# A change to a kernel

A Trainium2 kernel in raw Bass. Each change is traced through the code before it is run; then its result is given, and at the end why.

## The inputs

From the reference program:

~~~python
kernel_name = 'mk_sandwich_d1_jaxref_r4_6e304d'
~~~

The reference program's inputs, by name, type and shape:

~~~text
L0_attn_x: float32 [8, 1024, 256]
L0_attn_norm_w: float32 [256]
L0_attn_in_proj_w: float32 [256, 1024]
L0_attn_conv_w: float32 [512, 1, 4]
L0_attn_conv_b: float32 [512]
L0_attn_A_log: float32 [512, 16]
L0_attn_D: float32 [512]
L0_attn_x_proj_w: float32 [512, 33]
L0_attn_dt_proj_w: float32 [1, 512]
L0_attn_dt_proj_b: float32 [512]
L0_attn_out_proj_w: float32 [512, 256]
L0_ffn_gate_weight: float32 [16, 256]
L0_ffn_e_bias: float32 [16]
L0_ffn_gate_proj: float32 [16, 128, 256]
L0_ffn_up_proj: float32 [16, 128, 256]
L0_ffn_down_proj: float32 [16, 256, 128]
~~~

## The kernel

This version passes the check below. Parts that the changes do not touch are left out, as marked.

~~~python
from contextlib import ExitStack
import numpy as np
import concourse.bass as bass
from concourse import mybir
F32 = mybir.dt.float32
I32 = mybir.dt.int32
ALU = mybir.AluOpType
ACT = mybir.ActivationFunctionType
AX = mybir.AxisListType
P = 128
BATCH, SEQ, DM = (8, 1024, 256)
DI, NS, TAPS = (512, 16, 4)
NE, NG, DE, TOPK, TOPG = (16, 4, 128, 4, 2)
CH = 512
TB = CH // P
KM = DM // P
MT = DI // P
HALVES = SEQ // CH
NC = BATCH * HALVES
SG = 4
CB = P // SG
NSIG = NS // SG
NBETA = P // CB
GPC = MT * NSIG
NGRP = NC * GPC
HIST = TAPS - 1
NH, NTH, NWD = (3, 4, 4)
DVE_CONV = (0, 1)
PE_CONV = (2, 3)
MOFF = 10
LATE2 = GPC - MOFF
# ... lines 32 to 34 left out
assert NSIG == 4 and NBETA == 4 and MT == 4 and NE == GPC and KM == 2 and TB == 4
# ... lines 36 to 39 left out
FREED_BY = dict(xT0='xT0', xT1='xT1', b0='tap0', b1='tap1', b2='raw2', b3='raw3', k2='tap2', k3='tap3', z0='z0', z1='z1', z2='z2', z3='z3', xp='xd', db='dt', r0='rev0', r1='rev1', x0='x2T0', x1='x2T1', rt='ex', ct='cmT')
# ... lines 41 to 58 left out
    def __init__(self, sem, names, first=None):
        self.sem, self.names, self.per, self.first = (sem, names, len(names), first or names)
        assert len(set(names)) == len(names) and set(names) == set(self.first)
    def at(self, c, name):
        return c * self.per + (self.names if c else self.first).index(name) + 1
def sandwich_kernel(nc, x, w_in, w_out, w_gu, w_dn, w_x, w_rt, cols, alog, ebias, consts, sel_dt, out):
    with ExitStack() as ctx:
        def sb(name, shape, dt=F32):
            return ctx.enter_context(nc.sbuf_tensor(name, shape, dt))
        def pb(name):
            return ctx.enter_context(nc.psum_tensor(name, [P, 512], F32))
        def sem(name):
            return ctx.enter_context(nc.semaphore(name))
        def scratch(name, shape):
            return nc.dram_tensor(name, shape, F32, kind='Internal').ap()
        dt_d = scratch('dt_d', (NC * DI, CH))
        dx_d = scratch('dx_d', (NC * DI, CH))
        bc_d = scratch('bc_d', (NC * 2 * NS, CH))
# ... lines 77 to 84 stand in the diff
        Wdn = sb('Wdn', [P, NWD, DM])
        Wx = sb('Wx', [P, MT, 2 * NS + 1])
# ... lines 87 to 96 stand in the diff
        norm_w = Cols[:, MT * (TAPS + 4):MT * (TAPS + 4) + KM]
        ident = Cst[:, 0:P]
# ... lines 99 to 105 stand in the diff
        rn = flat[:, 0:TB * DM].rearrange('p (b h) -> p b h', b=TB)
        xT = sb('xT', [P, KM, CH])
        R = flat[:, 0:8 * TB * NE].rearrange('p (k e) -> p k e', k=8)
        my = sb('my', [P, TB, DM])[:, :, :]
        xd_cm = sb('xd_cm', [64 + NE, CH])
        xd, cmT = (xd_cm[0:2 * NS + 1, :], xd_cm[64:64 + NE, :])
        XB = sb('XB', [P, MT, HIST + CH])
        dt = XB[:, :, HIST:HIST + CH]
        XC = sb('XC', [P, 2, MT, CH])
        SZ = sb('SZ', [P, 2, MT, CH])
# ... lines 116 to 122 left out
        dtr = sb('dtr', [P, 2, NBETA, CH])
        dxr = sb('dxr', [P, 2, NBETA, CH])
        Bb = sb('Bb', [P, NSIG, CH])
        Cb = sb('Cb', [P, NSIG, CH])
        hs = sb('hs', [P, NH, NBETA, CH])
        carry = sb('carry', [P, GPC * NBETA])
        x1 = sb('x1', [P, 2, TB, DM])
        x2T = sb('x2T', [P, 2, KM, CH])
# ... lines 131 to 137 left out
        th = sb('th', [P, NTH, CH])
        cmb = sb('cmb', [P, 2, CH])
# ... lines 140 to 143 left out
        Y, Gp, Up, FP = (pb('Y'), pb('Gp'), pb('Up'), pb('FP'))
        MY = [pb('MY0'), pb('MY1')]
        banks = [FP, Gp, Up, MY[0], MY[1]]
        n_dve = Steps(sem('n_dve'), rsqrt_names('r') + ['nb'])
        e_act = Steps(sem('e_act'), ['sum', 'nm', 'sq', 'var', 'xr'])
        f_act = Steps(sem('f_act'), ['xT0', 'xT1', 'raw0', 'tap0', 'raw1', 'tap1', 'raw2', 'tap2', 'raw3', 'tap3', 'z0', 'silu_x', 'xd', 'dt', 'z1', 'z2', 'z3'],
            ['xT0', 'xT1', 'raw0', 'tap0', 'raw1', 'tap1', 'raw2', 'raw3', 'tap2', 'tap3', 'silu_x', 'z0', 'xd', 'dt', 'z1', 'z2', 'z3'])
        s_gate = sem('s_gate')
# ... lines 152 to 157 stand in the diff
        m_g, m_u, m_d, m_th, m_v, m_w, m_a = (sem(k) for k in ('m_g', 'm_u', 'm_d', 'm_th', 'm_v', 'm_w', 'm_a'))
        z_act = Steps(sem('z_act'), ['my', 'nm', 'sq', 'var', 'zn'])
        z_dve = Steps(sem('z_dve'), rsqrt_names('r') + ['nb'])
        ld_w, ld_w2, w_act, w_dve = (sem(k) for k in ('ld_w', 'ld_w2', 'w_act', 'w_dve'))
        ld_xin = sem('ld_xin')
        ld_x = [sem(f'ld_x{k}') for k in range(2)]
        ld_dt = [sem(f'ld_dt{k}') for k in range(2)]
        ld_dx = [sem(f'ld_dx{k}') for k in range(4)]
        ld_B = [sem(f'ld_B{s}') for s in range(NSIG)]
        ld_C = [sem(f'ld_C{s}') for s in range(NSIG)]
        ld_cm = [sem(f'ld_cm{k}') for k in range(2)]
        ld_wd = [sem(f'ld_wd{k}') for k in range(NWD)]
        st_dt, st_dx, st_xd, st_cm = (sem(k) for k in ('st_dt', 'st_dx', 'st_xd', 'st_cm'))
        st_out = [sem(f'st_out{k}') for k in range(2)]
        dt_0, dx_0, st_dt0, st_dx0 = (sem(k) for k in ('dt_0', 'dx_0', 'st_dt0', 'st_dx0'))
        x1_sum, out_sum, z_add = (sem(k) for k in ('x1_sum', 'out_sum', 'z_add'))
        block = ctx.enter_context(nc.Block())
        early = [(Cst, consts), (Cols, cols), (Win, w_in), (A, alog), (Wx, w_x), (SelDt, sel_dt)]
        late = [(Wout, w_out), (Wrt, w_rt), (Ebias, ebias), (Wgu, w_gu)]
# ... lines 177 to 180 left out
        slots = {GPC + MOFF + q: [q] for q in range(NC * NE)}
        last = GPC * (NC - 1) + MOFF
        for G in range(last, last + NE):
# ... lines 184 to 188 left out
        def groups():
            for p in range(-2, NC + 2):
                for g in range(GPC):
                    yield (p, g, p * GPC + g)
        @block.sync
        def _(sp):
            def load_weights(lot, done):
                for t, src in lot:
                    sp.dma_start(t[tuple((slice(None) for _ in src.shape))], src).then_inc(done, 16)
            def load_xin(c):
                if c > 0:
                    sp.wait_ge(fp_full, filled(c - 3, 'xT1'))
# ... lines 201 to 222 stand in the diff
                sp.dma_start(dxr[:, M % 2, 2 * k:2 * k + 2, :].rearrange('p b t -> p (b t)'), src.unsqueeze(1).broadcast_to([CB, SG, 2 * CH])).then_inc(ld_dx[2 * (M % 2) + k], 16)
            def load_B(c, s):
                if s == 0:
                    sp.wait_ge(st_xd, 16 * (c + 1))
                if c > 0:
                    sp.wait_ge(s_u, c * GPC - NSIG + s + 1)
                src = bc_d.rearrange('(c k s g) t -> c k s g t', c=NC, k=2, s=NSIG)[c, 0, s]
                sp.dma_start(Bb[:, s, :], src.unsqueeze(0).broadcast_to([CB, SG, CH])).then_inc(ld_B[s], 16)
            def load_C(c, s):
                if c > 0:
                    sp.wait_ge(s_c, c * GPC - NSIG + s + 1)
                src = bc_d.rearrange('(c k s g) t -> c k s g t', c=NC, k=2, s=NSIG)[c, 1, s]
                sp.dma_start(Cb[:, s, :], src.unsqueeze(0).broadcast_to([CB, SG, CH])).then_inc(ld_C[s], 16)
# ... lines 236 to 238 left out
                if q >= 2:
                    sp.wait_ge(m_a, q - 1)
                sp.dma_start(cmb[:, q % 2, :], cm_d[q].partition_broadcast(P)).then_inc(ld_cm[q % 2], 16)
            def load_wd(q):
                if q >= NWD:
                    sp.wait_ge(m_d, q - NWD + 1)
                sp.dma_start(Wdn[:, q % NWD, :], w_dn[:, q % NE, :]).then_inc(ld_wd[q % NWD], 16)
            def first_part():
# ... lines 247 to 255 stand in the diff
                load_dt(0)
                load_B(0, 1)
                load_C(0, 0)
# ... lines 259 to 267 stand in the diff
            load_xin(0)
            load_weights(early, ld_w)
            for p, g, G in groups():
                c = p + 1
                for q in experts_at(G - 1):
                    load_cm(q)
                for q in experts_at(G):
                    load_wd(q)
                if p == -1 and g == 8:
                    first_part()
                if in_f(p) and p >= 0:
                    if g == 8:
                        sp.wait_ge(f_act.sem, f_act.at(c, 'xd'))
# ... lines 281 to 290 stand in the diff
                if 0 <= p < NC:
                    M = p * MT
                    if g in (4, 8):
                        load_dt(M + g // NSIG + 1)
                        load_dx(M + g // NSIG + 1, 0)
                        load_dx(M + g // NSIG + 1, 1)
                    if g in (0, 1):
                        load_C(p, g + 2)
# ... lines 299 to 323 left out
                    load_dt(p * MT + 1)
                    load_dx(p * MT + 1, 0)
                    load_dx(p * MT + 1, 1)
                if p == 0 and g == 2:
                    load_weights(late, ld_w2)
            for k in range(2):
                sp.wait_ge(st_out[k], 16 * (NC // 2))
            sp.wait_ge(out_sum, 16 * (NC - 1))
# ... lines 332 to 337 stand in the diff
                    p0, f0 = FILL_AT[k]
                    if f0 in P_FILLS:
                        pe.wait_ge(p_act.sem, p_act.at(p0 - 1, FREED_BY[f0]))
                    else:
                        pe.wait_ge(f_act.sem, f_act.at(p0 + (2 if f0 in E_FILLS else 1), FREED_BY[f0]))
            def e_turn(p, q):
                c = p + 2
                bank_free(p, f'xT{q}')
                if q == 0:
                    pe.wait_ge(e_act.sem, e_act.at(c, 'xr'))
                for b in range(TB):
                    mm = pe.transpose(bank(p, f'xT{q}')[:, b * P:(b + 1) * P], xin[:, b, q * P:(q + 1) * P], ident)
                mm.then_inc(fp_full, 1)
            def f_in(p, f):
                c = p + (2 if f in E_FILLS else 1)
                bank_free(p, f)
                if f == 'b0':
                    pe.wait_ge(f_act.sem, f_act.at(c, 'xT1'))
                    if c == 0:
                        pe.wait_ge(w_dve, 1)
                c0 = (int(f[1]) + (MT if f[0] == 'z' else 0)) * P
                for q in range(KM):
                    mm = pe.matmul(bank(p, f)[:, :], Win[:, q, c0:c0 + P], xT[:, q, :], start=q == 0, stop=q == KM - 1)
                mm.then_inc(fp_full, 1)
            def f_conv(p, m):
                c = p + 1
                bank_free(p, f'k{m}')
                pe.wait_ge(f_act.sem, f_act.at(c, f'raw{m}'))
                if m == PE_CONV[0] and c > 0:
                    pe.wait_ge(f_dve.sem, f_dve.at(c - 1, 'hist'))
                if m == PE_CONV[0] and c == 0:
                    pe.wait_ge(w_dve, 2)
                for k in range(TAPS):
                    mm = pe.matmul(bank(p, f'k{m}')[:, :], Kdiag[:, PE_CONV.index(m) * TAPS + k, :], XB[:, m, k:k + CH], start=k == 0, stop=k == TAPS - 1)
                mm.then_inc(fp_full, 1)
            def f_x(p):
                c = p + 1
                bank_free(p, 'xp')
                pe.wait_ge(f_act.sem, f_act.at(c, 'silu_x'))
                for m in range(MT):
                    mm = pe.matmul(bank(p, 'xp')[0:2 * NS + 1, :], Wx[:, m, :], XC[:, c % 2, m, :], start=m == 0, stop=m == MT - 1)
                mm.then_inc(fp_full, 1)
            def f_dt(p):
                c = p + 1
                bank_free(p, 'db')
                pe.wait_ge(f_act.sem, f_act.at(c, 'xd'))
                pe.matmul(bank(p, 'db')[:, :], SelDt[:, :], xd[:, :], start=True, stop=True).then_inc(fp_full, 1)
            def p_out(p, k):
                c = p - 1
                bank_free(p, f'r{k}')
                if k == 0:
                    pe.wait_ge(p_act.sem, p_act.at(c, 'xn1'))
                    pe.wait_ge(y_gate, (c + 1) * MT)
                for b in (2 * k, 2 * k + 1):
                    o = FP[:, (b % 2) * DM:(b % 2 + 1) * DM]
                    for m in range(MT):
                        pe.matmul(o, SZ[:, c % 2, m, b * P:(b + 1) * P], Wout[:, m, :], start=m == 0, stop=False)
                    mm = pe.matmul(o, ident, rn[:, b, :], start=False, stop=True)
                mm.then_inc(fp_full, 1)
            def p_turn(p, q):
# ... lines 398 to 401 left out
                for b in range(TB):
                    mm = pe.transpose(FP[:, b * P:(b + 1) * P], rn[:, b, q * P:(q + 1) * P], ident)
                mm.then_inc(fp_full, 1)
            def p_route(p):
# ... lines 406 to 408 left out
                for b in range(TB):
                    for q in range(KM):
                        mm = pe.matmul(FP[:, b * NE:(b + 1) * NE], x2T[:, c % 2, q, b * P:(b + 1) * P], Wrt[:, q, :], start=q == 0, stop=q == KM - 1)
                mm.then_inc(fp_full, 1)
            def p_comb(p):
# ... lines 414 to 416 left out
                for b in range(TB):
                    mm = pe.transpose(FP[0:NE, b * P:(b + 1) * P], comb[:, b * NE:(b + 1) * NE], ident)
                mm.then_inc(fp_full, 1)
            def gate(q):
                c, e = divmod(q, NE)
# ... lines 422 to 425 left out
                for k in range(KM):
                    mm = pe.matmul(Gp[:, :], Wgu[:, k, e, 0:DE], x2T[:, c % 2, k, :], start=k == 0, stop=k == KM - 1)
                mm.then_inc(m_g, 1)
            def up(q):
                c, e = divmod(q, NE)
                if q >= 1:
                    pe.wait_ge(m_w, q)
                for k in range(KM):
                    mm = pe.matmul(Up[:, :], Wgu[:, k, e, DE:2 * DE], x2T[:, c % 2, k, :], start=k == 0, stop=k == KM - 1)
                mm.then_inc(m_u, 1)
            def down(q):
                c, e = divmod(q, NE)
                pe.wait_ge(m_a, q + 1)
                pe.wait_ge(ld_wd[q % NWD], 16 * (q // NWD + 1))
                if e == 0 and c > 0:
                    pe.wait_ge(z_act.sem, z_act.at(c - 1, 'my'))
                for b in range(TB):
                    mm = pe.matmul(MY[b // 2][:, (b % 2) * DM:(b % 2 + 1) * DM], th[:, q % NTH, b * P:(b + 1) * P], Wdn[:, q % NWD, :], start=e == 0 and b % 2 == 0, stop=e == NE - 1 and b % 2 == 1)
                mm.then_inc(m_d, 1)
# ... lines 445 to 459 stand in the diff
                e_turn(-2, 1)
                f_in(-2, 'b0')
                f_in(-2, 'b1')
                f_in(-1, 'b2')
                f_in(-1, 'b3')
                f_conv(-1, 2)
                f_conv(-1, 3)
                f_in(-1, 'z0')
                f_x(-1)
                f_dt(-1)
                for m in range(1, MT):
                    f_in(-1, f'z{m}')
                e_turn(-1, 0)
                e_turn(-1, 1)
                f_in(-1, 'b0')
                f_in(-1, 'b1')
            first_part()
            for p, g, G in groups():
                if p < 0:
                    continue
                F, R_ = (in_f(p), in_p(p))
                now = experts_at(G)
                if p == 1 and g == 2:
                    pe.wait_ge(ld_w2, 16 * len(late))
                if 0 <= G - 2 < NGRP:
                    add_states(G - 2)
                if now:
                    gate(now[0])
                    up(now[0])
# ... lines 489 to 516 left out
                if len(now) == 2:
                    gate(now[1])
                    up(now[1])
        @block.scalar
        def _(act):
            def decay(h):
                G, beta = divmod(h, NBETA)
                M = G // NSIG
                if h % (NSIG * NBETA) == 0:
                    act.wait_ge(ld_dt[M % 2], 16 * (M // 2 + 1))
                if h >= 2:
                    act.wait_ge(s_h, h - 1)
                k = h % (GPC * NBETA)
                act.activation(dA[h % 2][:, :], dtr[:, M % 2, beta, :], ACT.Exp, scale=A[:, k:k + 1]).then_inc(s_dA, 1)
            def tanh(q):
# ... lines 532 to 534 left out
                act.activation(th[:, q % NTH, :], Gp[:, :], ACT.Tanh, scale=0.5).then_inc(m_th, 1)
# ... lines 536 to 539 left out
            def variance(v, sq):
                return act.activation(v, sq, ACT.Copy, scale=1.0 / DM, bias=LN_EPS)
            dx_half = [flat[:, (TB + b) * DM:(TB + b + 1) * DM] for b in range(TB)]
            xb_half = [XB[:, b // 2, HIST + b % 2 * DM:HIST + (b % 2 + 1) * DM] for b in range(TB)]
            def e_sums(c):
                act.wait_ge(ld_xin, 16 * (c + 1))
                for b in range(TB):
                    ins = act.activation(xin[:, b, :], xin[:, b, :], ACT.Copy, accum_out=e_s[:, b:b + 1])
# ... lines 548 to 554 stand in the diff
                squares(xin, n_sq[:, 0:TB], n_nm[:, c % 4, TB:2 * TB], dx_half).then_inc(e_act.sem, 1)
                act.wait_ge(e_act.sem, e_act.at(c, 'sq'))
                act.activation(n_v[:, 0:TB], n_sq[:, 0:TB], ACT.Copy, scale=(1.0 + RMS_EPS) / DM, bias=LN_EPS * RMS_EPS)
                variance(n_v[:, TB:2 * TB], n_sq[:, 0:TB]).then_inc(e_act.sem, 1)
            def e_norm(c):
                act.wait_ge(n_dve.sem, n_dve.at(c, 'nb'))
                for b in range(TB):
                    ins = act.activation(xin[:, b, :], xin[:, b, :], ACT.Identity, scale=n_rs[:, c % 4, b:b + 1], bias=n_nb[:, c % 4, b:b + 1])
                ins.then_inc(e_act.sem, 1)
            def e_xT(p, q):
                act.wait_ge(fp_full, filled(p, f'xT{q}'))
                act.activation(xT[:, q, :], bank(p, f'xT{q}')[:, :], ACT.Copy).then_inc(f_act.sem, 1)
            def f_b(p, m):
                c = p + (2 if m in DVE_CONV else 1)
# ... lines 569 to 575 stand in the diff
                        act.wait_ge(s_y, (c - 2) * GPC + m * NSIG + 1)
                    act.activation(XC[:, c % 2, m, :], bank(p, f'b{m}')[:, :], ACT.Identity, scale=conv_w[:, m, HIST:HIST + 1], bias=conv_b[:, m:m + 1]).then_inc(f_act.sem, 1)
            def f_tap(p, m):
                c = p + 1
                act.wait_ge(fp_full, filled(p, f'k{m}'))
                if c >= 2:
                    act.wait_ge(s_y, (c - 2) * GPC + m * NSIG + 1)
                act.activation(XC[:, c % 2, m, :], bank(p, f'k{m}')[:, :], ACT.Identity, bias=conv_b[:, m:m + 1]).then_inc(f_act.sem, 1)
            def f_z(p, m):
                c = p + 1
                act.wait_ge(fp_full, filled(p, f'z{m}'))
                act.activation(SZ[:, c % 2, m, :], bank(p, f'z{m}')[:, :], ACT.Copy).then_inc(f_act.sem, 1)
            def f_silu(p):
                c = p + 1
                act.wait_ge(f_dve.sem, f_dve.at(c, f'c{HIST - 1}{DVE_CONV[-1]}'))
                act.wait_ge(f_act.sem, f_act.at(c, f'tap{PE_CONV[-1]}'))
                act.activation(XC[:, c % 2, :, :], XC[:, c % 2, :, :], ACT.Silu).then_inc(f_act.sem, 1)
            def f_silu_z(p):
                c = p + 1
                act.wait_ge(f_act.sem, f_act.at(c, 'z3'))
                act.activation(SZ[:, c % 2, :, :], SZ[:, c % 2, :, :], ACT.Silu).then_inc(s_gate, 1)
            def f_xd(p):
# ... lines 598 to 600 left out
                    act.wait_ge(st_xd, 16 * c)
                act.activation(xd[:, :], bank(p, 'xp')[0:2 * NS + 1, :], ACT.Copy).then_inc(f_act.sem, 1)
            def f_softplus(p):
                c = p + 1
                act.wait_ge(fp_full, filled(p, 'db'))
                act.wait_ge(f_dve.sem, f_dve.at(c, 'hist'))
                for m in range(MT):
                    ins = act.activation(dt[:, m, :], bank(p, 'db')[:, :], ACT.Softplus, scale=dt_w[:, m:m + 1], bias=dt_b[:, m:m + 1])
# ... lines 609 to 614 stand in the diff
                act.activation(carry[:, k:k + NBETA], hs[:, G % NH, :, CH - 1], ACT.Copy).then_inc(s_keep, 1)
            def p_xn(p, k):
                c = p - 1
# ... lines 618 to 624 stand in the diff
            def p_rev(p, k):
                act.wait_ge(fp_full, filled(p, f'r{k}'))
                for b in (2 * k, 2 * k + 1):
                    ins = act.activation(rn[:, b, :], FP[:, b % 2 * DM:(b % 2 + 1) * DM], ACT.Copy, accum_out=p_s[:, b:b + 1])
                ins.then_inc(p_act.sem, 1)
            def p_squares(p, k):
                c = p - 1
                act.wait_ge(p_act.sem, p_act.at(c, f'rev{k}'))
                nm = n_nm[:, (p + 2) % 4, 2 * TB:3 * TB]
                act.activation(nm[:, 2 * k:2 * k + 2], p_s[:, 2 * k:2 * k + 2], ACT.Copy, scale=-1.0 / DM).then_inc(p_act.sem, 1)
# ... lines 635 to 647 left out
            def p_ro(p):
                c = p - 1
                act.wait_ge(n_dve.sem, n_dve.at(p + 2, 'nb'))
                for b in range(TB):
                    ins = act.activation(rn[:, b, :], rn[:, b, :], ACT.Identity, scale=n_rs[:, (p + 2) % 4, 2 * TB + b:2 * TB + b + 1], bias=n_nb[:, (p + 2) % 4, 2 * TB + b:2 * TB + b + 1])
                ins.then_inc(p_act.sem, 1)
            def p_x2(p):
                c = p - 1
                act.wait_ge(p_dve.sem, p_dve.at(c, 'Bnb'))
                for b in range(TB):
                    ins = act.activation(rn[:, b, :], x1[:, c % 2, b, :], ACT.Identity, scale=p_w[:, 1, b:b + 1], bias=p_nb[:, b:b + 1])
# ... lines 659 to 665 left out
            def p_sig(p):
                c = p - 1
                act.wait_ge(fp_full, filled(p, 'rt'))
                act.activation(R[:, 0, :], FP[:, 0:TB * NE], ACT.Exp, scale=-1.0).then_inc(p_act.sem, 1)
                act.wait_ge(p_act.sem, p_act.at(c, 'ex'))
                act.activation(R[:, 0, :], R[:, 0, :], ACT.Copy, bias=1.0).then_inc(p_act.sem, 1)
            def p_comb(p):
# ... lines 673 to 676 left out
                for b in range(TB):
                    ins = act.activation(comb[:, b * NE:(b + 1) * NE], picked[:, b, 0:NE], ACT.Copy, scale=R[:, 7, 2 * TB + b:2 * TB + b + 1])
                ins.then_inc(p_act.sem, 1)
            def p_cmT(p):
# ... lines 681 to 683 left out
                act.activation(cmT[:, :], FP[0:NE, :], ACT.Copy, scale=0.5).then_inc(p_act.sem, 1)
            def z_my(c):
                p = c + 2
                act.wait_ge(m_d, (c + 1) * NE)
                if c > 0:
                    act.wait_ge(out_sum, 16 * c)
                for b in range(TB):
                    ins = act.activation(my[:, b, :], MY[b // 2][:, b % 2 * DM:(b % 2 + 1) * DM], ACT.Copy, accum_out=z_s[:, 0, b:b + 1])
# ... lines 692 to 701 stand in the diff
                act.activation(nm, z_s[:, 0, :], ACT.Copy, scale=-1.0 / DM).then_inc(z_act.sem, 1)
                act.wait_ge(z_act.sem, z_act.at(c, 'nm'))
                squares(my, sq, nm, waste).then_inc(z_act.sem, 1)
                act.wait_ge(z_act.sem, z_act.at(c, 'sq'))
                variance(v, sq).then_inc(z_act.sem, 1)
            def z_norm(c):
                if c < NC - 2:
                    act.wait_ge(n_dve.sem, n_dve.at(c + 5, 'nb'))
# ... lines 710 to 713 left out
                for b in range(TB):
                    ins = act.activation(my[:, b, :], my[:, b, :], ACT.Identity, scale=rs[:, b:b + 1], bias=nb[:, b:b + 1])
                ins.then_inc(z_act.sem, 1)
            def first_part():
# ... lines 718 to 742 left out
                act.wait_ge(w_dve, 3)
# ... lines 744 to 748 left out
            for p, g, G in groups():
# ... lines 750 to 752 left out
                if 0 <= p < NC:
                    decay(G * NBETA + 2)
                    decay(G * NBETA + 3)
# ... lines 756 to 777 left out
                if g == 5 and 0 <= p - 3 < NC - 2:
                    z_norm(p - 3)
                if g == 12 and NC - 2 <= p - 2 < NC:
                    z_squares(p - 2)
                if 0 <= G + 1 < NGRP:
                    decay((G + 1) * NBETA)
                    decay((G + 1) * NBETA + 1)
                if experts_at(G):
# ... lines 786 to 791 stand in the diff
                if F and g in (0, 4):
                    f_b(p, 2 + g // 4)
                if F and g == 1:
                    f_tap(p, PE_CONV[0])
                if R_ and g in (0, 1):
                    p_xn(p, g)
                if 0 <= p + 2 < NC and g == 2:
                    e_sums(p + 2)
# ... lines 800 to 808 left out
                    f_silu(p)
                if F and g == 7:
                    f_xd(p)
                if R_ and g == 8:
                    p_x2T(p, 1)
                if in_e(p) and g == 8:
                    e_norm(p + 2)
                if F and g == 9:
# ... lines 817 to 822 stand in the diff
                    f_z(p, 2)
                if g == 11 and 0 <= p - 2 < NC:
                    z_my(p - 2)
                if g == 12 and NC - 2 <= p - 2 < NC:
                    z_norm(p - 2)
                if in_e(p) and g == 12:
                    e_xT(p, 0)
                if F and g == 13:
# ... lines 831 to 834 left out
        def _(pool):
            def weigh(q):
                pool.wait_ge(m_w, q + 1)
                pool.wait_ge(ld_cm[q % 2], 16 * (q // 2 + 1))
                pool.tensor_tensor(th[:, q % NTH, :], th[:, q % NTH, :], cmb[:, q % 2, :], ALU.mult).then_inc(m_a, 1)
# ... lines 840 to 843 left out
            def read_out(G):
                c, m, s = (G // GPC, G // NSIG % MT, G % NSIG)
                if m == 0:
                    pool.wait_ge(ld_C[s], 16 * (c + 1))
                if c % HALVES < HALVES - 1:
                    pool.wait_ge(s_keep, c // HALVES * GPC + G % GPC + 1)
                else:
                    pool.wait_ge(s_h, (G + 1) * NBETA)
                pool.tensor_tensor(hs[:, G % NH, :, :], hs[:, G % NH, :, :], Cb[:, s, :].unsqueeze(1).broadcast_to([P, NBETA, CH]), ALU.mult).then_inc(s_c, 1)
            for p, g, G in groups():
# ... lines 854 to 857 left out
                if 0 <= G < NGRP:
                    pool.wait_ge(s_u, G + 1)
                for q in experts_at(G - 2):
                    weigh(q)
                if 0 <= G - 1 < NGRP:
                    read_out(G - 1)
        @block.vector
        def _(dve):
            def prepare():
                dve.wait_ge(ld_w, 16 * len(early))
# ... lines 868 to 875 stand in the diff
                dve.memset(picked[:, :, NE:], 1e-20)
                dve.memset(XB[:, :, 0:HIST], 0.0).then_inc(w_dve, 1)
                dve.wait_ge(w_act, 1)
                dve.tensor_scalar(A[:, :], A[:, :], -1.0, None, ALU.mult).then_inc(w_dve, 1)
                dve.wait_ge(w_dve, 3)
            def newton(steps, c, tag, v, y, a):
                def done(name):
                    dve.wait_ge(steps.sem, steps.at(c, f'{tag}_{name}'))
                dve.tensor_scalar(y.bitcast(I32), v.bitcast(I32), -0.5, RSQRT_MAGIC, ALU.mult, ALU.add).then_inc(steps.sem, 1)
                done('guess')
                dve.scalar_tensor_tensor(out=a, in0=y, scalar=-RSQRT_K, in1=y, op0=ALU.mult, op1=ALU.mult).then_inc(steps.sem, 1)
                done('a0')
                dve.tensor_tensor(a, a, v, ALU.mult).then_inc(steps.sem, 1)
                done('t0')
                dve.scalar_tensor_tensor(out=a, in0=a, scalar=1.25 / RSQRT_K, in1=a, op0=ALU.add, op1=ALU.mult).then_inc(steps.sem, 1)
                done('q0')
                dve.scalar_tensor_tensor(out=y, in0=a, scalar=1.875, in1=y, op0=ALU.add, op1=ALU.mult).then_inc(steps.sem, 1)
                done('y0')
                dve.scalar_tensor_tensor(out=a, in0=y, scalar=-0.5, in1=y, op0=ALU.mult, op1=ALU.mult).then_inc(steps.sem, 1)
                done('a1')
                dve.tensor_tensor(a, a, v, ALU.mult).then_inc(steps.sem, 1)
                done('t1')
                dve.scalar_tensor_tensor(out=y, in0=a, scalar=1.5, in1=y, op0=ALU.add, op1=ALU.mult).then_inc(steps.sem, 1)
                done('y1')
            def norms(p):
# ... lines 901 to 910 left out
                dve.tensor_tensor(n_nb[:, i % 4, c0:c1], n_nm[:, i % 4, c0:c1], n_rs[:, i % 4, c0:c1], ALU.mult).then_inc(n_dve.sem, 1)
            def conv(p, m):
                c = p + 1
                dve.wait_ge(f_act.sem, f_act.at(c, f'tap{m}'))
                if m == DVE_CONV[0] and c > 0:
                    dve.wait_ge(f_dve.sem, f_dve.at(c - 1, 'hist'))
                xc = XC[:, c % 2, m, :]
                for k in range(HIST):
                    if k > 0:
                        dve.wait_ge(f_dve.sem, f_dve.at(c, f'c{k - 1}{m}'))
                    dve.scalar_tensor_tensor(out=xc, in0=XB[:, m, k:k + CH], scalar=conv_w[:, m, k:k + 1], in1=xc, op0=ALU.mult, op1=ALU.add).then_inc(f_dve.sem, 1)
            def keep_history(p):
# ... lines 923 to 925 left out
                if c % HALVES < HALVES - 1:
                    dve.tensor_scalar(XB[:, :, 0:HIST], XB[:, :, CH:CH + HIST], 1.0, None, ALU.mult).then_inc(f_dve.sem, 1)
                else:
                    dve.memset(XB[:, :, 0:HIST], 0.0).then_inc(f_dve.sem, 1)
            def f_dx(p):
                c = p + 1
                if c == 0:
                    dve.wait_ge(dt_0, 1)
                    dve.tensor_tensor(DX[:, 0, :], dt[:, 0, :], XC[:, 0, 0, :], ALU.mult).then_inc(dx_0, 1)
                dve.wait_ge(f_act.sem, f_act.at(c, 'dt'))
                if in_p(p):
                    dve.wait_ge(p_act.sem, p_act.at(p - 1, 'comb'))
                if c == 0:
                    dve.tensor_tensor(DX[:, 1:, :], dt[:, 1:, :], XC[:, 0, 1:, :], ALU.mult).then_inc(f_dve.sem, 1)
                else:
                    dve.tensor_tensor(DX[:, :, :], dt, XC[:, c % 2, :, :], ALU.mult).then_inc(f_dve.sem, 1)
            def inputs(G):
                c, M, s = (G // GPC, G // NSIG, G % NSIG)
                if s == 0:
                    for k in range(2):
                        dve.wait_ge(ld_dx[2 * (M % 2) + k], 16 * (M // 2 + 1))
                if M % MT == 0:
                    dve.wait_ge(ld_B[s], 16 * (c + 1))
                if G >= NH:
                    dve.wait_ge(s_y, G - NH + 1)
                dve.tensor_tensor(hs[:, G % NH, :, :], dxr[:, M % 2, :, :], Bb[:, s, :].unsqueeze(1).broadcast_to([P, NBETA, CH]), ALU.mult).then_inc(s_u, 1)
            def scan(G, beta):
                c, h = (G // GPC, G * NBETA + beta)
                k = G % GPC * NBETA + beta
                if beta == 0:
                    dve.wait_ge(s_u, G + 1)
                first = 0.0
                if c % HALVES:
                    if beta == 0:
                        dve.wait_ge(s_keep, c // HALVES * GPC + G % GPC + 1)
                    first = carry[:, k:k + 1]
                dve.wait_ge(s_dA, h + 1)
                hv = hs[:, G % NH, beta, :]
                dve.tensor_tensor_scan(hv, dA[h % 2][:, :], hv, first, ALU.mult, ALU.add).then_inc(s_h, 1)
            def y_out(G):
                c, m = (G // GPC, G // NSIG % MT)
# ... lines 967 to 969 left out
                dve.tensor_tensor(SZ[:, c % 2, m, :], Y[:, :], SZ[:, c % 2, m, :], ALU.mult).then_inc(y_gate, 1)
            def p_scale2(p):
# ... lines 972 to 974 left out
                dve.tensor_tensor(p_nb[:, :], n_nm[:, c % 4, TB:2 * TB], p_w[:, 1, :], ALU.mult).then_inc(p_dve.sem, 1)
            NGB = TB * NG
            den, score, sfc, tmp, eq, le, cs = (R[:, k, :] for k in range(7))
            q4 = sfc.rearrange('p (g e) -> p g e', e=NE // NG)
# ... lines 979 to 982 left out
            g_j = gv.unsqueeze(2).broadcast_to([P, TB, NG, NG])
            g_i = gv.unsqueeze(3).broadcast_to([P, TB, NG, NG])
            bg = before_g.rearrange('p (i j) -> p i j', i=NG).unsqueeze(1).broadcast_to([P, TB, NG, NG])
            over = flat[:, 5 * TB * NE:7 * TB * NE].rearrange('p (b i k j) -> p b i k j', b=TB, i=NG, k=2)
            gg, ge = (over[:, :, :, k, :] for k in range(2))
            t4 = tmp.rearrange('p (g e) -> p g e', e=NE // NG)
            per_b = lambda v: v.rearrange('p (b e) -> p b e', b=TB)
            wide = lambda v: v.unsqueeze(2).broadcast_to([P, TB, NE])
# ... lines 991 to 993 left out
            def route_groups(p):
# ... lines 995 to 1006 left out
                done('hs')
# ... lines 1008 to 1012 left out
                dve.tensor_tensor(ge, ge, bg, ALU.mult).then_inc(p_dve.sem, 1)
                done('gq')
                dve.tensor_reduce(gr, flat[:, 5 * TB * NE:7 * TB * NE].rearrange('p (g j) -> p g j', j=2 * NG), AX.X, ALU.add).then_inc(p_dve.sem, 1)
                done('gr')
                dve.scalar_tensor_tensor(out=t4, in0=gr.unsqueeze(2).broadcast_to([P, NGB, NE // NG]), scalar=float(TOPG), in1=q4, op0=ALU.is_lt, op1=ALU.mult).then_inc(p_dve.sem, 1)
            def route_experts(p):
# ... lines 1019 to 1030 left out
                dve.tensor_tensor_scan(cs, not_first, eq, 0.0, ALU.mult, ALU.add).then_inc(p_dve.sem, 1)
# ... lines 1032 to 1034 left out
                dve.tensor_tensor(eq, cs, eq, ALU.mult).then_inc(p_dve.sem, 1)
# ... lines 1036 to 1038 left out
                dve.scalar_tensor_tensor(out=chosen, in0=per_b(eq), scalar=1.0, in1=per_b(score), op0=ALU.add, op1=ALU.mult).then_inc(p_dve.sem, 1)
# ... lines 1040 to 1043 left out
            def expert_gate(q):
                dve.wait_ge(m_th, q + 1)
                dve.scalar_tensor_tensor(out=th[:, q % NTH, :], in0=th[:, q % NTH, :], scalar=1.0, in1=Gp[:, :], op0=ALU.add, op1=ALU.mult).then_inc(m_v, 1)
            def expert_up(q):
                dve.wait_ge(m_u, q + 1)
                dve.wait_ge(m_v, q + 1)
                dve.tensor_tensor(th[:, q % NTH, :], Up[:, :], th[:, q % NTH, :], ALU.mult).then_inc(m_w, 1)
            def z_scale(c):
# ... lines 1052 to 1054 left out
                dve.tensor_tensor(z_nb[:, :], z_s[:, 2, :], z_w[:, 1, :], ALU.mult).then_inc(z_dve.sem, 1)
# ... lines 1056 to 1062 left out
            for p, g, G in groups():
# ... lines 1064 to 1081 left out
                if g != 9 and G % NSIG == 1 and 0 <= G - 2 < NGRP:
                    y_out(G - 2)
                if F and g in (2, 3):
                    conv(p, g - 2)
# ... lines 1086 to 1096 left out
                if g == 9 and 0 <= G - 2 < NGRP:
# ... lines 1098 to 1106 left out
                if 0 <= G + 1 < NGRP:
                    inputs(G + 1)
def kernel(**inputs):
    import concourse.bacc as bacc
    from concourse.bass_utils import run_bass_kernel_spmd
    g = {k.removeprefix('L0_'): np.asarray(v) for k, v in inputs.items()}
    tiles = lambda a: np.ascontiguousarray(a.reshape(-1, P, *a.shape[1:]).swapaxes(0, 1))
    eye = np.eye(P, dtype=np.float32)
# ... lines 1115 to 1133 stand in the diff
        a = np.ascontiguousarray(a)
        feed[f'in_{name}'] = a
        args.append(nc.dram_tensor(f'in_{name}', a.shape, mybir.dt.from_np(a.dtype), kind='ExternalInput').ap())
    o = nc.dram_tensor('out_0', (BATCH * SEQ, DM), F32, kind='ExternalOutput').ap()
    sandwich_kernel(nc, *args, o)
    r = run_bass_kernel_spmd(nc, [feed], core_ids=[0])
    return r.results[0]['out_0'].reshape(BATCH, SEQ, DM)
~~~

## The check

Each version is built for the chip and then run in the instruction-level simulator with its race detector on. The run must end, and the outputs must be finite and agree with the reference within bounds. A version can fail by a data race, a semaphore race, a deadlock, NaN or inf, wrong values, a read of memory that it has not written, or a refusal by the build. The simulator fills memory that was never written with NaN and refuses most reads of bytes that still belong to an earlier tile.

## Change 1, to the kernel above

~~~diff
--- before.py
+++ after.py
@@ -77,8 +77,8 @@
         cm_d = scratch('cm_d', (NC * NE, CH))
         def tokens(t, c):
             return t.rearrange('(c b p) h -> c p b h', b=TB, p=P)[c]
-        def channels(t, c):
-            return t.rearrange('(c m p) t -> c p m t', m=MT, p=P)[c]
+        def channels(t, c, b):
+            return t.rearrange('(c m k b) t -> c b k m t', m=MT, k=CB, b=NBETA)[c, b]
         Win = sb('Win', [P, KM, 2 * DI])
         Wout = sb('Wout', [P, MT, DM])
         Wgu = sb('Wgu', [P, KM, NE, 2 * DE])
@@ -87,10 +87,9 @@
         Wrt = sb('Wrt', [P, KM, NE])
         Cols = sb('Cols', [P, MT * (TAPS + 4) + KM])
         A = sb('A', [P, GPC * NBETA])
-        Ddiag = sb('Ddiag', [P, MT, P])
         Kdiag = sb('Kdiag', [P, len(PE_CONV) * TAPS, P])
         Ebias = sb('Ebias', [P, TB * NE])
-        Cst = sb('Cst', [P, P + CB + NG * NG + TB * NE + P])
+        Cst = sb('Cst', [P, P + CB + NG * NG + TB * NE])
         SelDt = sb('SelDt', [2 * NS + 1, P])
         conv_w = Cols[:, 0:MT * TAPS].rearrange('p (m k) -> p m k', m=MT)
         conv_b, dt_w, dt_b, d_col = (Cols[:, MT * (TAPS + k):MT * (TAPS + k + 1)] for k in range(4))
@@ -99,7 +98,6 @@
         sel_y = Cst[:, P:P + CB]
         before_g = Cst[:, P + CB:P + CB + NG * NG]
         not_first = Cst[:, P + CB + NG * NG:P + CB + NG * NG + TB * NE]
-        to_y = Cst[:, P + CB + NG * NG + TB * NE:]
         xin = sb('xin', [P, TB, DM])
         DX = sb('DX', [P, MT, CH])
         flat = DX[:, :, :].rearrange('p m t -> p (m t)')
@@ -152,6 +150,7 @@
         f_dve = Steps(sem('f_dve'), [f'c{k}{m}' for m in DVE_CONV for k in range(HIST)] + ['hist', 'dx'])
         fp_full = sem('fp_full')
         s_u, s_dA, s_h, s_keep, s_c, s_y, y_gate = (sem(k) for k in ('s_u', 's_dA', 's_h', 's_keep', 's_c', 's_y', 'y_gate'))
+        y_first, y_seed = (sem('y_first'), sem('y_seed'))
         route = ['score', 'sfc', 'ps', 'hs', 'gs', 'geq', 'ggt', 'gq', 'gr', 'tmp', 'top', 'le', 'eq', 'nle', 'cs', 'ok', 'oke', 'sel', 'w', 'ws', 'wr']
         p_dve = Steps(sem('p_dve'), rsqrt_names('q') + ['Bnb'] + route)
         p_act = Steps(sem('p_act'), ['xn0', 'xn1', 'rev0', 'nm0', 'rev1', 'nm1', 'sq', 'var', 'ro', 'sq2', 'var2', 'x2', 'x2T0', 'x2T1', 'ex', 'sig', 'comb', 'cmT'])
@@ -201,22 +200,22 @@
                 sp.dma_start(xin[:, :, :], tokens(x, c)).then_inc(ld_xin, 16)
             def load_dt(M):
                 if M == 0:
-                    sp.wait_ge(st_dt0, 16)
+                    sp.wait_ge(st_dt0, 16 * NBETA)
                 elif M == 1:
-                    sp.wait_ge(st_dt, 16)
+                    sp.wait_ge(st_dt, 16 * NBETA)
                 elif M % MT == 0:
-                    sp.wait_ge(st_dt, 16 * (M // MT + 1))
+                    sp.wait_ge(st_dt, 16 * NBETA * (M // MT + 1))
                 if M >= 2:
                     sp.wait_ge(s_dA, (M - 1) * NSIG * NBETA)
                 src = dt_d.rearrange('(M c b) t -> M c (b t)', b=NBETA, c=CB)[M]
                 sp.dma_start(dtr[:, M % 2, :, :].rearrange('p b t -> p (b t)'), src.unsqueeze(1).broadcast_to([CB, SG, NBETA * CH])).then_inc(ld_dt[M % 2], 16)
             def load_dx(M, k):
                 if M == 0:
-                    sp.wait_ge(st_dx0, 16)
+                    sp.wait_ge(st_dx0, 16 * NBETA)
                 elif M == 1:
-                    sp.wait_ge(st_dx, 16)
+                    sp.wait_ge(st_dx, 16 * NBETA)
                 elif M % MT == 0:
-                    sp.wait_ge(st_dx, 16 * (M // MT + 1))
+                    sp.wait_ge(st_dx, 16 * NBETA * (M // MT + 1))
                 if M >= 2:
                     sp.wait_ge(s_u, (M - 1) * NSIG)
                 src = dx_d.rearrange('(M c k b) t -> M k c (b t)', k=2, b=2, c=CB)[M, k]
@@ -247,9 +246,11 @@
                 sp.wait_ge(f_act.sem, f_act.at(0, 'xd'))
                 sp.dma_start(bc_d.rearrange('(c r) t -> c r t', c=NC)[0], xd[0:2 * NS, :]).then_inc(st_xd, 16)
                 sp.wait_ge(dt_0, 1)
-                sp.dma_start(channels(dt_d, 0)[:, 0, :], dt[:, 0, :]).then_inc(st_dt0, 16)
+                for b in range(NBETA):
+                    sp.dma_start(channels(dt_d, 0, b)[:, 0, :], dt[b * CB:(b + 1) * CB, 0, :]).then_inc(st_dt0, 16)
                 sp.wait_ge(dx_0, 1)
-                sp.dma_start(channels(dx_d, 0)[:, 0, :], DX[:, 0, :]).then_inc(st_dx0, 16)
+                for b in range(NBETA):
+                    sp.dma_start(channels(dx_d, 0, b)[:, 0, :], DX[b * CB:(b + 1) * CB, 0, :]).then_inc(st_dx0, 16)
                 load_B(0, 0)
                 load_dx(0, 0)
                 load_dx(0, 1)
@@ -259,9 +260,11 @@
                 sp.wait_ge(f_act.sem, f_act.at(0, 'dt'))
                 sp.wait_ge(ld_dx[1], 16)
                 sp.wait_ge(ld_dt[0], 16)
-                sp.dma_start(channels(dt_d, 0)[:, 1:, :], dt[:, 1:, :]).then_inc(st_dt, 16)
+                for b in range(NBETA):
+                    sp.dma_start(channels(dt_d, 0, b)[:, 1:, :], dt[b * CB:(b + 1) * CB, 1:, :]).then_inc(st_dt, 16)
                 sp.wait_ge(f_dve.sem, f_dve.at(0, 'dx'))
-                sp.dma_start(channels(dx_d, 0)[:, 1:, :], DX[:, 1:, :]).then_inc(st_dx, 16)
+                for b in range(NBETA):
+                    sp.dma_start(channels(dx_d, 0, b)[:, 1:, :], DX[b * CB:(b + 1) * CB, 1:, :]).then_inc(st_dx, 16)
                 load_B(0, 2)
                 load_C(0, 1)
                 load_B(0, 3)
@@ -281,10 +284,12 @@
                         sp.dma_start(bc_d.rearrange('(c r) t -> c r t', c=NC)[c], xd[0:2 * NS, :]).then_inc(st_xd, 16)
                     if g == 10:
                         sp.wait_ge(f_act.sem, f_act.at(c, 'dt'))
-                        sp.dma_start(channels(dt_d, c), dt).then_inc(st_dt, 16)
+                        for b in range(NBETA):
+                            sp.dma_start(channels(dt_d, c, b), dt[b * CB:(b + 1) * CB, :, :]).then_inc(st_dt, 16)
                     if g == 11:
                         sp.wait_ge(f_dve.sem, f_dve.at(c, 'dx'))
-                        sp.dma_start(channels(dx_d, c), DX[:, :, :]).then_inc(st_dx, 16)
+                        for b in range(NBETA):
+                            sp.dma_start(channels(dx_d, c, b), DX[b * CB:(b + 1) * CB, :, :]).then_inc(st_dx, 16)
                 if in_p(p) and g == 10:
                     sp.wait_ge(p_act.sem, p_act.at(p - 1, 'cmT'))
                     sp.dma_start(cm_d.rearrange('(c e) t -> c e t', c=NC)[p - 1], cmT[:, :]).then_inc(st_cm, 16)
@@ -332,6 +337,7 @@
         @block.tensor
         def _(pe):
             pe.wait_ge(ld_w, 16 * len(early))
+            pe.matmul(Y[:, :], ident, Win[:, 0, 0:CH], start=True, stop=True).then_inc(y_first, 1)
             def bank_free(p, f):
                 k = max((n for n in range(FILL_NO[p, f]) if bank_no(*FILL_AT[n]) == bank_no(p, f)), default=None)
                 if k is not None:
@@ -445,15 +451,10 @@
             def add_states(G):
                 c, m, s = (G // GPC, G // NSIG % MT, G % NSIG)
                 if s == 0:
-                    if G > 0:
-                        pe.wait_ge(y_gate, G // NSIG)
-                    pe.wait_ge(f_act.sem, f_act.at(c, 'silu_x'))
-                    if G == 0:
-                        pe.wait_ge(w_dve, 2)
-                    pe.matmul(Y[:, :], Ddiag[:, m, :], XC[:, c % 2, m, :], start=True, stop=False)
+                    pe.wait_ge(y_seed, G // NSIG + 1)
                 pe.wait_ge(s_c, G + 1)
                 for beta in range(NBETA):
-                    mm = pe.matmul(Y[beta * CB:(beta + 1) * CB, :], sel_y, hs[:, G % NH, beta, :], start=False, stop=s == NSIG - 1, tile_position=(0, beta * CB))
+                    mm = pe.matmul(Y[beta * CB:(beta + 1) * CB, :], sel_y, hs[:, G % NH, beta, :], start=False, stop=s == NSIG - 1, tile_position=(0, beta * CB), skip_group_check=True)
                 mm.then_inc(s_y, 1)
             def first_part():
                 e_turn(-2, 0)
@@ -548,7 +549,7 @@
                 ins.then_inc(e_act.sem, 1)
             def e_squares(c):
                 if c >= 2:
-                    act.wait_ge(st_dx, 16 * min(c - 1, NC))
+                    act.wait_ge(st_dx, 16 * NBETA * min(c - 1, NC))
                 act.wait_ge(e_act.sem, e_act.at(c, 'sum'))
                 act.activation(n_nm[:, c % 4, 0:2 * TB].rearrange('p (k b) -> p k b', k=2), e_s[:, :].unsqueeze(1).broadcast_to([P, 2, TB]), ACT.Copy, scale=-1.0 / DM).then_inc(e_act.sem, 1)
                 act.wait_ge(e_act.sem, e_act.at(c, 'nm'))
@@ -569,7 +570,7 @@
                 act.wait_ge(fp_full, filled(p, f'b{m}'))
                 if m == 0 and c > 0:
                     act.wait_ge(f_dve.sem, f_dve.at(c - 1, 'dx'))
-                    act.wait_ge(st_dt, 16 * c)
+                    act.wait_ge(st_dt, 16 * NBETA * c)
                 act.activation(XB[:, m, HIST:], bank(p, f'b{m}')[:, :], ACT.Copy).then_inc(f_act.sem, 1)
                 if m in DVE_CONV:
                     if c >= 2:
@@ -609,6 +610,14 @@
                     if c == 0 and m == 0:
                         ins.then_inc(dt_0, 1)
                 ins.then_inc(f_act.sem, 1)
+            def y_begin(M):
+                c, m = divmod(M, MT)
+                act.wait_ge(f_act.sem, f_act.at(c, 'silu_x'))
+                if M > 0:
+                    act.wait_ge(y_gate, M)
+                else:
+                    act.wait_ge(y_first, 1)
+                act.activation(Y[:, :], XC[:, c % 2, m, :], ACT.Identity, scale=d_col[:, m:m + 1]).then_inc(y_seed, 1)
             def keep_ends(G):
                 k = G % GPC * NBETA
                 act.wait_ge(s_h, (G + 1) * NBETA)
@@ -618,7 +627,7 @@
                 if k == 0:
                     act.wait_ge(ld_x[c % 2], 16 * (c // 2 + 1))
                     act.wait_ge(n_dve.sem, n_dve.at(c, 'nb'))
-                    act.wait_ge(st_dx, 16 * min(p + 1, NC))
+                    act.wait_ge(st_dx, 16 * NBETA * min(p + 1, NC))
                 for b in (2 * k, 2 * k + 1):
                     ins = act.activation(rn[:, b, :], x1[:, c % 2, b, :], ACT.Identity, scale=n_rs[:, c % 4, TB + b:TB + b + 1], bias=n_nb[:, c % 4, TB + b:TB + b + 1])
                 ins.then_inc(p_act.sem, 1)
@@ -692,10 +701,10 @@
                 ins.then_inc(z_act.sem, 1)
             def z_squares(c):
                 if c < NC - 2:
-                    act.wait_ge(st_dx, 16 * min(c + 4, NC))
+                    act.wait_ge(st_dx, 16 * NBETA * min(c + 4, NC))
                     nm, sq, waste, v = (n_nm[:, (c + 5) % 4, 3 * TB:], n_sq[:, 2 * TB:], dx_half, n_v[:, 3 * TB:])
                 else:
-                    act.wait_ge(st_dt, 16 * NC)
+                    act.wait_ge(st_dt, 16 * NBETA * NC)
                     act.wait_ge(f_dve.sem, f_dve.at(NC - 1, 'dx'))
                     nm, sq, waste, v = (z_s[:, 2, :], z_s[:, 1, :], xb_half, z_w[:, 0, :])
                 act.wait_ge(z_act.sem, z_act.at(c, 'my'))
@@ -786,6 +795,8 @@
                     tanh(experts_at(G)[0])
                 if 0 <= p < NC and p % HALVES < HALVES - 1:
                     keep_ends(G)
+                if g in (1, 5, 13) and 0 <= G - 1 < NGRP:
+                    y_begin((G - 1) // NSIG)
                 if p == 0 and g == 0:
                     f_b(-1, 0)
                     f_b(-1, 1)
@@ -817,6 +828,8 @@
                     f_softplus(p)
                 if R_ and g == 9:
                     p_comb(p)
+                if g == 9 and 0 <= G - 1 < NGRP:
+                    y_begin((G - 1) // NSIG)
                 if R_ and g == 10:
                     p_cmT(p)
                 if F and g == 11:
@@ -868,8 +881,6 @@
                 for q in range(KM):
                     ins = dve.tensor_scalar(Win[:, q, :], Win[:, q, :], norm_w[:, q:q + 1], None, ALU.mult)
                 ins.then_inc(w_dve, 1)
-                for m in range(MT):
-                    dve.tensor_scalar(Ddiag[:, m, :], to_y, d_col[:, m:m + 1], None, ALU.mult)
                 for m in PE_CONV:
                     for k in range(TAPS):
                         dve.tensor_scalar(Kdiag[:, PE_CONV.index(m) * TAPS + k, :], ident, conv_w[:, m, k:k + 1], None, ALU.mult)
@@ -1115,19 +1126,16 @@
     order = list(range(1, 2 * NS + 1)) + [0]
     gate = g['ffn_gate_proj'].transpose(2, 0, 1)
     up = g['ffn_up_proj'].transpose(2, 0, 1)
-    alog = g['attn_A_log'].reshape(MT, CB, NBETA, NSIG, SG).transpose(1, 4, 0, 3, 2).reshape(P, GPC * NBETA)
+    alog = g['attn_A_log'].reshape(MT, NBETA, CB, NSIG, SG).transpose(2, 4, 0, 3, 1).reshape(P, GPC * NBETA)
     col = lambda a: tiles(a.reshape(DI, 1))[:, :, 0]
     conv = tiles(g['attn_conv_w'].reshape(DI, TAPS)).reshape(P, MT * TAPS)
     j_ = np.arange(NG)
-    y_order = np.arange(P).reshape(CB, NBETA).T.reshape(-1)
-    all_y = (np.arange(MT)[:, None] * P + y_order[None, :]).reshape(-1)
-    w_in = np.concatenate([g['attn_in_proj_w'][:, :DI], g['attn_in_proj_w'][:, DI:][:, all_y]], axis=1)
-    w_out = g['attn_out_proj_w'][all_y]
+    w_in, w_out = (g['attn_in_proj_w'], g['attn_out_proj_w'])
     before_g = (j_[None, :] < j_[:, None]).astype(np.float32).reshape(1, -1)
     not_first = np.tile((np.arange(NE) > 0).astype(np.float32), TB).reshape(1, -1)
     sel_dt = np.zeros((2 * NS + 1, P), np.float32)
     sel_dt[2 * NS] = 1.0
-    arrays = dict(x=np.ascontiguousarray(g['attn_x'].reshape(BATCH * SEQ, DM)), w_in=tiles(w_in), w_out=tiles(w_out), w_gu=tiles(np.concatenate([gate, up], axis=2)), w_dn=np.ascontiguousarray(g['ffn_down_proj'].transpose(2, 0, 1)), w_x=tiles(g['attn_x_proj_w'][:, order]), w_rt=tiles(np.ascontiguousarray(g['ffn_gate_weight'].T)), cols=np.concatenate([conv, col(g['attn_conv_b']), col(g['attn_dt_proj_w']), col(g['attn_dt_proj_b']), col(g['attn_D']), tiles(g['attn_norm_w'].reshape(DM, 1))[:, :, 0]], axis=1), alog=alog, ebias=np.broadcast_to(np.tile(g['ffn_e_bias'], TB), (P, TB * NE)), consts=np.concatenate([eye, np.repeat(np.eye(CB, dtype=np.float32), SG, axis=0), np.broadcast_to(before_g, (P, NG * NG)), np.broadcast_to(not_first, (P, TB * NE)), eye[:, y_order]], axis=1), sel_dt=sel_dt)
+    arrays = dict(x=np.ascontiguousarray(g['attn_x'].reshape(BATCH * SEQ, DM)), w_in=tiles(w_in), w_out=tiles(w_out), w_gu=tiles(np.concatenate([gate, up], axis=2)), w_dn=np.ascontiguousarray(g['ffn_down_proj'].transpose(2, 0, 1)), w_x=tiles(g['attn_x_proj_w'][:, order]), w_rt=tiles(np.ascontiguousarray(g['ffn_gate_weight'].T)), cols=np.concatenate([conv, col(g['attn_conv_b']), col(g['attn_dt_proj_w']), col(g['attn_dt_proj_b']), col(g['attn_D']), tiles(g['attn_norm_w'].reshape(DM, 1))[:, :, 0]], axis=1), alog=alog, ebias=np.broadcast_to(np.tile(g['ffn_e_bias'], TB), (P, TB * NE)), consts=np.concatenate([eye, np.repeat(np.eye(CB, dtype=np.float32), SG, axis=0), np.broadcast_to(before_g, (P, NG * NG)), np.broadcast_to(not_first, (P, TB * NE))], axis=1), sel_dt=sel_dt)
     nc = bacc.Bacc('TRN2', target_bir_lowering=False, num_devices=1, dynamic_dma_scratch_size=2048)
     feed, args = ({}, [])
     for name, a in arrays.items():
~~~

### Trace

1. Inventory.
- `channels(t, c, b)` now yields [k, m, t] for one beta; DRAM rows are m*128 + k*4 + b.
- `Ddiag` and `to_y` go; `Cst` shrinks by 128 columns, as does the `consts` array.
- New semaphores `y_first` and `y_seed`.
- Each dt/dx store becomes four 32-partition DMAs; waits on `st_dt`, `st_dx`, `st_dt0`, `st_dx0` scale by NBETA = 4.
- PE's first instruction after `ld_w` is a matmul into `Y` from `ident` and `Win[:, 0, 0:CH]`.
- `add_states` loses its start matmul and waits on `y_seed`; the beta matmuls get `skip_group_check=True`.
- ACT gets `y_begin(M)`, writing D*x into `Y`, at g = 1, 5, 9, 13.
- DVE `prepare` loses the Ddiag build.
- The host changes the `alog` order and stops permuting `w_in` and `w_out`.

2. Does the channel order stay consistent? The store sends dt partition b*32 + k to row m*128 + k*4 + b. `load_dt` reads `'(M c b) t -> M c (b t)'`, so SBUF partition (k, sg) at beta holds row k*4 + beta, which is channel beta*32 + k. Sample: channel 37 is b = 1, k = 5, row 21, read back at c = 5, b = 1. `load_dx` splits b into two halves of the same row order. `alog` as (MT, NBETA, CB, NSIG, SG) transposed (2, 4, 0, 3, 1) gives partition (k, sg), column (m, s, beta), agreeing with `k = h % (GPC * NBETA)`. The output `Y[beta*CB:(beta+1)*CB]` holds channels beta*32 + k, natural order, which the unpermuted z columns, `w_out` rows and `d_col` match.

3. Do the store shapes and legality hold? Destination `channels(dt_d, 0, b)[:, 0, :]` is [32, 512] against `dt[b*32:(b+1)*32, 0, :]`, also [32, 512]. The 1: form is [32, 3, 512] on both sides. Partitions come from dim 0 alone, as the SBUF side needs.

4. Do the counts add up? Chunk 0: `st_dt0` 4*16 = 64, `st_dt` 64 from the 1: part. Chunk c: 64*(c+1), up to 1024 at c = 15; `s_h` also ends at 16*16*4 = 1024. Waits: M = 1 uses 64, M = 4 uses 128, matching. `f_b` for c waits 64*c, e.g. c = 1 waits 64 before XB is rewritten, and `e_squares`, `p_xn`, `z_squares` are scaled too. Can a later chunk's stores fill an earlier count? The c+1 dt store waits on dt of c+1, whose ACT chain passes `f_b`'s `st_dt` wait for all of chunk c; no for dt. The dx uses waits of the same pattern as before, with NBETA in each printed one. Any further use in left-out lines cannot be inspected.

5. Does seeding from ACT accumulate? The Trainium skill's PSUM page says ScalarE writes leave the `has_written` bits alone, a matmul without the first flag adds where the bit is set, and a nonzero seed is kept only there. The new matmul has `start=True`, 128 rows by 512 columns, so every bit of `Y`'s bank becomes set. `banks` is `[FP, Gp, Up, MY[0], MY[1]]`, so no fill reaches `Y`, and the only other start on it, in `add_states`, is removed. Bits therefore stay set through all 64 tiles.

6. Are the `Y` accesses ordered? `y_begin(0)` waits `y_first` 1, after the matmul. `y_begin(M)` waits `y_gate` M, after `y_out` of tile M-1 read the bank, which itself follows that tile's last matmul. PE waits `y_seed` M+1 before the next adds. Collisions in that bank are closed by these three.

7. The removed block held waits on `y_gate`, `silu_x` and `w_dve` 2. `y_gate` and `silu_x` move to `y_begin`. `w_dve` 2 covered Ddiag, now gone; Kdiag's own wait is in `f_conv`: `if m == PE_CONV[0] and c == 0`. XC read by `y_begin` is rewritten for c+2 after `s_y` of that tile's first group, which follows the seed.

8. Could the seeds deadlock? ACT at G = 5 runs `y_begin(1)`, needing `y_gate` 1 from DVE's `y_out(3)` at G = 5. That needs `s_y` 4, from PE's `add_states(3)` at G = 5, needing Pool's `read_out(3)` at G = 4. `add_states(4)` on PE comes at G = 6, after the seed is asked for. DVE `inputs(8)` at G = 7 needs `s_y` 5, from PE at G = 6. At the first trip, G = 1 seeds tile 0 and PE adds state 0 at G = 2. The last, M = 63, comes at G = 253. No cycle shows in the printed lines; the order inside left-out lines at g = 9 is not visible.

9. Who writes what the first matmul reads? It reads `ident`, within `Cst`, loaded under `ld_w` and never rewritten in print. It also reads `Win[:, 0, 0:CH]`. PE has passed only `pe.wait_ge(ld_w, 16 * len(early))`. DVE in `prepare` passes the same wait, `dve.wait_ge(ld_w, 16 * len(early))`, and the next lines are:
`for q in range(KM): ins = dve.tensor_scalar(Win[:, q, :], Win[:, q, :], norm_w[:, q:q + 1], None, ALU.mult)`.
At q = 0 that writes `Win[:, 0, 0:1024]` in place, covering all 512 columns that PE reads, on all 128 partitions.

10. Is there an order between them? The signal that the scaling is done is `ins.then_inc(w_dve, 1)`; the older reader `f_in` waits for it with `pe.wait_ge(w_dve, 1)` at b0, c = 0. The new matmul precedes that. In the other direction, DVE would need a wait that covers the matmul, such as one on `y_first`; the only printed waiter of `y_first` is ACT's `y_begin(0)`, much later. `prepare`'s lines from the `ld_w` wait to the scaling are contiguous, so no hidden wait lies there. The architecture page states that engines run in parallel and synchronise only through semaphores. Both start on the same event, `ld_w` reaching 96, and touch the same bytes.

11. Does it matter that the product is discarded? `y_begin(0)` overwrites `Y`, so the values would come out the same whichever scaling is read. The access pair is still a read and a write of the same SBUF bytes with nothing ordering them, which the check counts as a race.

12. Weighing: layout, counts, seeding and bank order hold. The one fault is the unordered pair on `Win[:, 0, 0:512]`: PE's read for `y_first` against DVE's in-place scaling, both released by `ld_w`. It arises at the very start, on every schedule. The forecast is a data race reported by the detector on `Win`.

Verdict before the run: it fails with a data race (chance of passing: 5 in 100).

### Result

The version failed with a data race.

~~~text
RaceCondition: Single-core race (core 0)
WRITE(Win) without proper synchronization with prior op READ(Win) which is PE instruction #1, but this WRITE is only synchronized with PE instructions through #0.
Prior Instruction I-2138 :  PE Matmult wait:S[ld_w]>=96 out=[dt.float32@Y_set:[[512, 128], [1, 512]]] in=[dt.float32@Win_set:[[2048, 128], [1, 512]], dt.float32@Cst_set:[[240, 128], [1, 128]]] start_tensor_calc=True stop_tensor_calc=True tile_size=(128, 128) tile_position=(0, 0)  update:S[y_first]++1
Current Instruction I-15706 : DVE TensorScalarPtr wait:S[ld_w]>=96 out=[dt.float32@Win_set:[[2048, 128], [1, 1024]]] in=[dt.float32@Win_set:[[2048, 128], [1, 1024]], dt.float32@Cols_set+32:[[34, 128], [1, 1]]] op0=AluOpType.mult reverse0=False op1=AluOpType.bypass reverse1=False apply_transpose=False is_tensor_scalar_addr=False is_scalar_tensor_tensor=False is_tensor_tensor_scan=False negate_second_output=False 
~~~

## Trying a fix

Steps 9 and 10 found this: PE instruction #1, the matmul incrementing `y_first`, reads 512 columns of `Win`; the DVE WRITE of 1024 columns covers them. Both wait only for `ld_w` at 96, so `w_dve` at 1 must precede the read.

~~~diff
--- before.py
+++ after.py
@@ -338,4 +338,5 @@
         def _(pe):
             pe.wait_ge(ld_w, 16 * len(early))
+            pe.wait_ge(w_dve, 1)
             pe.matmul(Y[:, :], ident, Win[:, 0, 0:CH], start=True, stop=True).then_inc(y_first, 1)
             def bank_free(p, f):
~~~

The last scaling write of `Win` increments `w_dve` to 1, so the matmul now follows both in-place writes. Within `prepare`, DVE reaches that increment after only the `ld_w` wait, so no cycle arises. Later increments of `w_dve` come from the same engine in order, and `f_in` already uses this wait. The remaining risk is a fault hidden behind the early stop: the seeded accumulation in `Y`, the scaled store counts, or a left-out wait. The printed lines show none. Chance of passing: 88 in 100.

The patched version passed the check.

The run confirms the one added wait; the version was not run on a chip. It cures the fault, since the read now follows both in-place writes. Its place orders more than needed: `e_turn(-2, 0)` and `e_turn(-2, 1)`, which do not read `Win`, now queue behind the scaling. Issuing the matmul in `first_part` after `f_in(-2, 'b0')`, which makes the same wait, would leave them free of it. `e_turn(-2, 0)` also waits for `xr`, which `e_norm` raises only after the vector engine's `nb`; whether that already comes after the scaling rests on left-out lines. "So no cycle arises" rests partly on the left-out lines that call `prepare`; the run bears it out.

## Why change 1 failed

The rule comes from the message: a write must be ordered after an earlier read of the same bytes on another engine, or the read after the write. A load's semaphore releases both engines and orders neither against the other. Before the change, the wait for `w_dve` in `f_in` at b0, c = 0 came ahead of the PE reads of `Win`.

On a chip (not run) this pair would likely do no harm. The product only sets the `has_written` bits, which the PSUM page says ScalarE writes leave alone. `y_begin(0)` waits for `y_first` and overwrites all of `Y`, and a read leaves `Win` intact.

The trace in hindsight. The forecast of the trace was right. Steps 9 and 10 decided it.

Step 8 has a false number: `inputs(8)` "needs `s_y` 5, from PE at G = 6". With NH = 3, `dve.wait_ge(s_y, G - NH + 1)` gives 6, raised by `add_states(5)` at G = 7. The step's conclusion survives: `y_seed` 2 is asked for at G = 5, before that.

Steps 4 and 8 left unseen lines open. The patched version keeps the seeding, the stores and the scaled counts, and adds only a wait before the first matmul, so in the simulator those doubts close. No second fault showed.

To carry over. When an instruction is added right after an engine's wait for a load, ahead of the waits that its older readers make, check whether another engine rewrites its operands in place after the same load; the load's semaphore does not order the two, even if the result is thrown away.
